# A change to a kernel

A Trainium2 kernel in raw Bass. Each change is traced through the code before it is run; then its result is given, and at the end why.

## The inputs

From the reference program:

~~~python
kernel_name = 'mk_seq_postln_d2_jaxref_r8_1ad02a'
~~~

The reference program's inputs, by name, type and shape:

~~~text
L0_attn_x: float32 [4, 512, 256]
L0_attn_Wq: float32 [256, 256]
L0_attn_Wk: float32 [256, 256]
L0_attn_Wv: float32 [256, 256]
L0_attn_Wo: float32 [256, 256]
L0_attn_Wb: float32 [256, 16]
L0_ffn_amp_w: float32 [256, 256]
L0_ffn_amp_b: float32 [256]
L0_ffn_ph_w: float32 [256, 256]
L0_ffn_ph_b: float32 [256]
L0_ffn_ent_w: float32 [2, 256, 1024]
L0_ffn_ent_b: float32 [2, 1024]
L0_ffn_ent_pw: float32 [2, 1024, 256]
L0_ffn_ent_pb: float32 [2, 256]
L0_ffn_path_w: float32 [2, 2, 256, 256]
L0_ffn_path_b: float32 [2, 2, 256]
L0_ffn_phase: float32 [2, 2, 256]
L0_ffn_ln3_g: float32 [2, 256]
L0_ffn_ln3_b: float32 [2, 256]
L0_ffn_ln4_g: float32 [2, 256]
L0_ffn_ln4_b: float32 [2, 256]
L1_attn_c_attn_w: float32 [288, 256]
L1_attn_c_attn_b: float32 [288]
L1_attn_c_proj_w: float32 [256, 256]
L1_attn_c_proj_b: float32 [256]
L1_ffn_Wg: float32 [256, 8]
L1_ffn_W: float32 [8, 256, 256]
L1_ffn_b: float32 [8, 256]
~~~

## The kernel

This version passes the check below. Parts that the changes do not touch are left out, as marked.

~~~python
from contextlib import ExitStack
import numpy as np
import concourse.bass as bass
from concourse import mybir
ALU = mybir.AluOpType
ACT = mybir.ActivationFunctionType
AX = mybir.AxisListType
F32 = mybir.dt.float32
BF16 = mybir.dt.bfloat16
P = 128
B, N, D, H = 4, 512, 256, 16
HD = D // H
KD = D // P
R = 32
NT = N // R
G4 = 4
NG = NT // G4
HG = H // 4
CH = 16
# ... lines 20 to 30 left out
    def sem(name):
        held.append(nc.alloc_semaphore(prefix + name))
        return held[-1]
    return sem
def bcast(ap, dims):
    return bass.AP(tensor=ap.tensor, offset=ap.offset, ap=[list(ap.ap[0])] + [list(d) for d in dims])
def rows_bcast(dram, offset, n):
    return bass.AP(tensor=dram.tensor, offset=dram.offset + offset, ap=[[0, P], [1, n]])
def phase_qkv(nc, g):
    with ExitStack() as ctx:
        sb = lambda n, s, d=F32: ctx.enter_context(nc.sbuf_tensor(n, s, d))
        sem = semaphores(nc, ctx, "")
# ... lines 43 to 61 left out
        ps = g.ps
# ... lines 63 to 65 left out
        def _(sp):
            for b in range(B):
                sp.dma_start(g.X[R * b:R * b + R, :, :], x_d[b].rearrange("(c i) d -> i c d", i=R)).then_inc(ld_x, 16)
            sp.dma_start(g.idf[:, :], g.ident_d).then_inc(ld_c, 16)
# ... lines 70 to 82 left out
        def _(act):
            for j, wd in enumerate((g.Wq, g.Wk, g.Wv)):
                act.dma_start(w[:, :, j * D:(j + 1) * D], wd.rearrange("(k p) n -> p k n", p=P)).then_inc(ld_w, 16)
# ... lines 86 to 104 left out
            for q in range(NG + 1):
# ... lines 106 to 109 left out
                if q < NG:
                    act.wait_ge(v_sb, (q + 1) * G4)
                    gs = slice(q * G4, (q + 1) * G4)
                    nc.scalar.activation(g.beta[:, gs, :], g.beta[:, gs, :], ACT.Exp, scale=-1.0).then_inc(bexp, 1)
# ... lines 114 to 119 left out
                if q < NG:
                    act.wait_ge(ss_ok, q + 1)
                    act.wait_ge(pad_ok, 5)
                    nc.scalar.activation(ss[:, :, :], ss[:, :, :], ACT.Sqrt, bias=g.eps[:, 1:2]).then_inc(rs_ok, 1)
        @block.vector
        def _(dve):
            nc.vector.memset(g.eps[:, 0:1], EPS_LN).then_inc(pad_ok, 1)
            nc.vector.memset(g.eps[:, 1:2], EPS_L2).then_inc(pad_ok, 1)
# ... lines 128 to 130 left out
            def evac(c):
                dve.wait_ge(v_ps, c + 1)
                nc.vector.tensor_copy(g.VK[:, c, :, 0:HD], ps[:, 4 + c % 2, 0:D].rearrange("p (h e) -> p h e", h=H))
                nc.vector.tensor_copy(g.beta[:, c, :], ps[:, 4 + c % 2, D:D + H]).then_inc(v_sb, 1)
            def group(q):
                gs = slice(q * G4, (q + 1) * G4)
                rs = slice(q % 2 * G4, q % 2 * G4 + G4)
                be = g.beta[:, gs, :]
                dve.wait_ge(bexp, q + 1)
                nc.vector.tensor_scalar(be, be, 0.5, 0.5, ALU.mult, ALU.add).then_inc(beta_ok, 1)
# ... lines 141 to 148 left out
                nc.vector.tensor_tensor(t1v, qv, cv, ALU.mult).then_inc(cos_ok, 1)
                dve.wait_ge(beta_ok, 2 * q + 1)
                nc.vector.reciprocal(be, be).then_inc(beta_ok, 1)
# ... lines 152 to 154 left out
                nc.vector.tensor_reduce(ss[:, :, :], t2[:, :, D:].rearrange("p c (h e) -> p c h e", e=HD), AX.X, ALU.add).then_inc(ss_ok, 1)
                dve.wait_ge(sin_ok, 4 * (q + 1))
                dve.wait_ge(cos_ok, q + 1)
                nc.vector.tensor_tensor(qk[:, rs, D:], t1[:, :, D:], t2[:, :, D:], ALU.add).then_inc(rot_ok, 1)
                dve.wait_ge(rs_ok, 2 * q + 1)
                nc.vector.reciprocal(ss[:, :, :], ss[:, :, :]).then_inc(rs_ok, 1)
# ... lines 161 to 163 left out
                nc.vector.tensor_tensor(qp[:, :, :, HD:2 * HD], t1v[:, :, 0:H, :], t2[:, :, 0:D].rearrange("p c (h e) -> p c h e", e=HD), ALU.add).then_inc(rot_ok, 1)
# ... lines 165 to 180 left out
        def _(pool):
            def group(q):
                gs = slice(q * G4, (q + 1) * G4)
                rs = slice(q % 2 * G4, q % 2 * G4 + G4)
# ... lines 185 to 189 left out
                nc.gpsimd.tensor_tensor(t2[:, :, D:], qk[:, rs, D:], qk[:, rs, D:], ALU.mult).then_inc(sq_ok, 1)
                for h in (0, H):
                    if h:
                        pool.wait_ge(ss_ok, q + 1)
                    for lo, hi in ((0, 8), (8, 0)):
                        sv = bcast(sinT[:, gs, lo:lo + 8], [[HD, G4], [0, H], [1, 8]])
                        nc.gpsimd.tensor_tensor(t2v[:, :, h:h + H, lo:lo + 8], qv[:, :, h:h + H, hi:hi + 8], sv, ALU.mult).then_inc(sin_ok, 1)
# ... lines 197 to 202 left out
                nc.gpsimd.tensor_tensor(kn[:, :, :, 0:HD], kv, bcast(ss[:, :, :], [[H, G4], [1, H], [0, HD]]), ALU.mult).then_inc(kn_ok, 1)
                pool.wait_ge(kn_ok, q + 1)
                pool.wait_ge(beta_ok, 2 * q + 2)
                nc.gpsimd.tensor_tensor(g.KBP[:, gs, :, HD:2 * HD], kn[:, :, :, 0:HD], bcast(g.beta[:, gs, :], [[H, G4], [1, H], [0, HD]]), ALU.mult).then_inc(kb_ok, 1)
# ... lines 207 to 260 left out
def phase_delta(nc, g):
    ps = g.ps
    UW = g.KT
    NV, NB2 = 3, 2 * NT
    with ExitStack() as both:
        sb = lambda n, s, d=F32: both.enter_context(nc.sbuf_tensor(n, s, d))
        VA = sb("v_new", [P, NV, H, 2 * HD])
        IS = sb("eye_and_state", [P, 2, B, 2, 2, HD])
# ... lines 269 to 271 left out
def delta_blocks(nc, g, ps, UW, VA, IS, eye, minus, half):
    with ExitStack() as ctx:
        sb = lambda n, s, d=F32: ctx.enter_context(nc.sbuf_tensor(n, s, d))
        sem = semaphores(nc, ctx, "")
# ... lines 276 to 290 left out
        def diagonal(copy, c, b):
            r = slice(R * b, R * b + R)
            src = ps[r, 4 * (c % 2):4 * (c % 2) + 4, :].rearrange("p j (q m) -> p j q m", q=HG)[:, :, :, R * b:R * b + R].rearrange("p j q (f m) -> p j q f m", f=2)
# ... lines 294 to 296 left out
        def load_blocks(eng, q, hf):
            eng.wait_ge(gram_st[q], 16)
            for b in range(B):
                p0 = 2 * NT * b + 8 * q + hf
                src = bass.AP(tensor=g.gram_d.tensor, offset=((R * b + CH * hf) * NT + 4 * q) * 2 * CH * H + hf * CH * H,
                              ap=[[2 * CH * H, 4], [NT * 2 * CH * H, CH], [1, CH * H]])
                eng.dma_start(L[p0:p0 + 7:2, :, :, :].rearrange("p j h i -> p j (h i)"), src).then_inc(l_ok, 16)
        def load_inverse(eng, n, hf):
# ... lines 305 to 309 left out
            for b in range(B):
                r0, p0 = R * b + CH * hf, 2 * NT * b + 4 * n + hf
                src = bass.AP(tensor=g.inv_d.tensor, offset=p0 * CH * CH * H, ap=[[CH * H, CH], [2 * CH * CH * H, 2], [1, CH * H]])
                eng.dma_start(TD[n % ND][r0:r0 + CH, :, 2 * b + hf, :, :].rearrange("p c h i -> p c (h i)"), src).then_inc(td_ld[n % ND], 16)
# ... lines 314 to 338 left out
        def _(dve):
# ... lines 340 to 344 left out
            for j in range(CH - 1):
# ... lines 346 to 354 left out
                nc.vector.tensor_tensor(t, a, tj, ALU.mult).then_inc(t_step, 1)
                dve.wait_ge(t_step, 2 * j + 1)
                nc.vector.tensor_tensor(ti, ti, t, ALU.subtract).then_inc(t_step, 1)
# ... lines 358 to 377 left out
        def _(pool):
# ... lines 379 to 386 left out
            for f in range(2):
                for q in range(2):
                    nc.gpsimd.tensor_copy(IS[:, f, :, :, q, :], bcast(eye[:, :], [[0, B], [HD, 2], [1, HD]])).then_inc(start_ok, 1)
            pool.wait_ge(bh_ok, 1)
            pool.wait_ge(l_ok, 16 * 2 * B * NQ)
            for j0, j1 in zip(LA, LA[1:] + [CH]):
                lj = L[:, j0:j1, :, :].rearrange("p j h i -> p (j h) i")
                nc.gpsimd.tensor_tensor(lj, lj, bcast(bh[:, j0:j1, :], [[1, (j1 - j0) * H], [0, CH]]), ALU.mult).then_inc(la_ok, 1)
# ... lines 395 to 398 left out
        def _(sp):
            sp.wait_ge(g.beta_st, 16)
            for b in range(B):
                for hf in range(2):
                    src = bass.AP(tensor=g.beta_d.tensor, offset=(R * b + CH * hf) * NT * H, ap=[[H, NT], [NT * H, CH], [1, H]])
                    p0 = 2 * NT * b + hf
                    sp.dma_start(bl[p0:p0 + 2 * NT - 1:2, :, :], src).then_inc(bl_ok, 16)
# ... lines 406 to 418 left out
def delta_scan(nc, g, ps, UW, VA, IS, minus, half, NV, NB2):
    with ExitStack() as ctx:
        sem = semaphores(nc, ctx, "")
# ... lines 422 to 453 left out
        def _(dve):
            for s in range(1, NB2):
                for f in range(2):
# ... lines 457 to 459 left out
                    for j in range(2):
                        st = IS[:, f, :, j, :, :].rearrange("p b q e -> p b (q e)")
                        nc.vector.scalar_tensor_tensor(out=st, in0=ps[:, 4 * f:4 * f + 4, 2 * HD * j:2 * HD * (j + 1)], scalar=minus[:, j:j + 1], in1=st,
                                                       op0=ALU.mult, op1=ALU.add).then_inc(is_ok[f], 1)
        @block.scalar
        def _(act):
            for s in range(NB2):
                for f in range(2):
# ... lines 468 to 470 left out
                    nc.scalar.activation(VA[:, s % NV, 8 * f:8 * f + 8, 0:HD].rearrange("p (q x j) e -> p q x j e", q=2, x=2),
                                         ps[:, 4 * f:4 * f + 2, VO:2 * VO].rearrange("p x (q j e) -> p q x j e", q=2, j=2), ACT.Copy,
                                         scale=half[:, s % 2:s % 2 + 1]).then_inc(vn_ok[f], 1)
# ... lines 474 to 509 left out
def phase_attention(nc, g, name, OT, QT, KT, streamed, max_row, va):
    with ExitStack() as ctx:
        sb = lambda n, s, d=F32: ctx.enter_context(nc.sbuf_tensor(f"{name}_{n}", s, d))
        sem = semaphores(nc, ctx, f"{name}_")
        ps = g.ps
# ... lines 515 to 596 left out
        def _(dve):
            nc.vector.memset(mx[:, :, :, :], 0.0).then_inc(zero_ok, 1)
            dve.wait_ge(zero_ok, 1)
            for n, (G, u) in enumerate(ROW_ORDER):
# ... lines 601 to 611 left out
                else:
                    if G >= 2:
                        dve.wait_ge(e_ps, 2 * UNITS * (G - 1))
                    nc.vector.tensor_tensor(QM[:, G % 2, :], QT(b, gq), ps[:, row_bank(G, UNITS, 0), :], ALU.add).then_inc(row_ok, 1)
        @block.scalar
        def _(act):
# ... lines 618 to 621 left out
            for G in range(NGRP):
                for u in range(UNITS):
                    for i in range(2):
# ... lines 625 to 628 left out
                        nc.scalar.activation(PT[:, G % 2, 2 * (u % 2) + i, o:o + w], ps[:, e_bank(G, u, i), 0:w], ACT.Exp, scale=SCALE).then_inc(x_ok, 1)
# ... lines 630 to 642 left out
class LayerNorm:
    def __init__(self, nc, ctx, name, eps):
        self.nc = nc
        sb = lambda n, s: ctx.enter_context(nc.sbuf_tensor(f"{name}_{n}", s, F32))
        sem = semaphores(nc, ctx, f"{name}_")
        self.eps = eps
        self.st, self.mv, self.sd, self.rs = sb("stats", [P, 4, 6]), sb("mean_var", [P, 4, 2]), sb("std", [P, 4, 1]), sb("rstd", [P, 4, 1])
        self.nm, self.nm_ok = sb("neg_mean_rstd", [P, 4, 1]), sem("neg_mean_rstd_ok")
        self.st_ok, self.mv_ok, self.sd_ok, self.rs_ok, self.y_ok = sem("stats_ok"), sem("mean_var_ok"), sem("std_ok"), sem("rstd_ok"), sem("normalized")
    def stats(self, dve, n, x):
        nc, s = self.nc, n % 4
        if n >= 4:
            dve.wait_ge(self.y_ok, n - 3)
        nc.vector.bn_stats(self.st[:, s, :], x).then_inc(self.st_ok, 1)
    def mean_var(self, dve, n):
        dve.wait_ge(self.st_ok, n + 1)
        self.nc.vector.bn_aggr(self.mv[:, n % 4, :], self.st[:, n % 4, :]).then_inc(self.mv_ok, 1)
    def std(self, act, n):
        act.wait_ge(self.mv_ok, n + 1)
        if n >= 4:
            act.wait_ge(self.rs_ok, n - 3)
        self.nc.scalar.activation(self.sd[:, n % 4, :], self.mv[:, n % 4, 1:2], ACT.Sqrt, bias=self.eps).then_inc(self.sd_ok, 1)
    def rstd(self, dve, n):
        dve.wait_ge(self.sd_ok, n + 1)
        self.nc.vector.reciprocal(self.rs[:, n % 4, :], self.sd[:, n % 4, :]).then_inc(self.rs_ok, 1)
    def shift(self, dve, n):
        s = n % 4
        dve.wait_ge(self.rs_ok, n + 1)
        self.nc.vector.scalar_tensor_tensor(out=self.nm[:, s, :], in0=self.mv[:, s, 0:1], scalar=-1.0, in1=self.rs[:, s, :],
                                            op0=ALU.mult, op1=ALU.mult).then_inc(self.nm_ok, 1)
    def apply_act(self, act, n, out, x):
        s = n % 4
        act.wait_ge(self.nm_ok, n + 1)
        self.nc.scalar.activation(out, x, ACT.Identity, scale=self.rs[:, s, :], bias=self.nm[:, s, :]).then_inc(self.y_ok, 1)
    def apply(self, dve, n, out, x):
        s = n % 4
        dve.wait_ge(self.rs_ok, n + 1)
        self.nc.vector.tensor_scalar(out, x, self.mv[:, s, 0:1], self.rs[:, s, :], ALU.subtract, ALU.mult).then_inc(self.y_ok, 1)
def phase_out_proj(nc, g, name, OT, load_w, bias):
    with ExitStack() as ctx:
        sb = lambda n, s, d=F32: ctx.enter_context(nc.sbuf_tensor(f"{name}_{n}", s, d))
        sem = semaphores(nc, ctx, f"{name}_")
        ps = g.ps
# ... lines 686 to 688 left out
        o_ps, rec_ok, on_ok, t_ps, t_sb, y_ps, u_ok, b_ok = (sem("rows_psum"), sem("inv_sum_ok"), sem("heads_ok"), sem("headsT_psum"), sem("headsT_sbuf"),
                                                           sem("proj_psum"), sem("residual_added"), sem("bias_added"))
        w_ld = sem("w_loaded")
        ln = LayerNorm(nc, ctx, name, g.eps[:, 0:1])
# ... lines 693 to 698 left out
        def _(pe):
            def rows(c):
                if c >= 2:
                    pe.wait_ge(on_ok, c - 1)
                for q in range(HG):
                    last = nc.tensor.transpose(ps[:, c % 2, q * P:(q + 1) * P], OT[:, q, c, :], g.idf[:, :])
                last.then_inc(o_ps, 1)
            def headsT(c):
# ... lines 707 to 709 left out
                for k in range(KD):
                    last = nc.tensor.transpose(ps[:, 2 + c % 2, k * P:(k + 1) * P], on[:, c % 2, k * P:(k + 1) * P], g.idf[:, :])
                last.then_inc(t_ps, 1)
            def project(c):
# ... lines 714 to 716 left out
                if c >= 2:
                    pe.wait_ge(u_ok, c - 1)
                for k in range(KD):
                    last = nc.tensor.matmul(ps[:, 4 + c % 2, 0:D], onT[:, c % 2, k, :], W[:, k, :], start=(k == 0), stop=(k == KD - 1))
                last.then_inc(y_ps, 1)
# ... lines 722 to 730 left out
        def _(dve):
            def heads(c):
                dve.wait_ge(o_ps, c + 1)
                if c >= 2:
                    dve.wait_ge(t_ps, c - 1)
                v = ps[:, c % 2, :].rearrange("p (h e) -> p h e", h=H)
                nc.vector.reciprocal(rec[:, c % 2, :], v[:, :, HD]).then_inc(rec_ok, 1)
                dve.wait_ge(rec_ok, c + 1)
                nc.vector.tensor_tensor(on[:, c % 2, :].rearrange("p (h e) -> p h e", h=H), v[:, :, 0:HD],
                                        bcast(rec[:, c % 2, :], [[1, H], [0, HD]]), ALU.mult).then_inc(on_ok, 1)
            def residual(c):
                dve.wait_ge(y_ps, c + 1)
                if bias is not None:
                    dve.wait_ge(b_ok, c + 1)
                nc.vector.tensor_tensor(g.X[:, c, :], g.X[:, c, :], ps[:, 4 + c % 2, 0:D], ALU.add).then_inc(u_ok, 1)
            for c in range(NT + 4):
                if 4 <= c:
                    ln.rstd(dve, c - 4)
                if 2 <= c < NT + 2:
                    residual(c - 2)
                if c < NT:
                    heads(c)
                if 2 <= c < NT + 2:
                    dve.wait_ge(u_ok, c - 1)
                    ln.stats(dve, c - 2, g.X[:, c - 2, :])
                if 4 <= c:
                    ln.apply(dve, c - 4, g.X[:, c - 4, :], g.X[:, c - 4, :])
                if 2 <= c < NT + 2:
                    ln.mean_var(dve, c - 2)
        @block.scalar
        def _(act):
            for c in range(NT):
                act.wait_ge(t_ps, c + 1)
                if c >= 2:
                    act.wait_ge(y_ps, c - 1)
                nc.scalar.copy(onT[:, c % 2, :, :], ps[:, 2 + c % 2, 0:KD * P].rearrange("p (k m) -> p k m", k=KD)).then_inc(t_sb, 1)
                if c >= 3:
                    ln.std(act, c - 3)
            for c in range(NT - 3, NT):
                ln.std(act, c)
        @block.gpsimd
        def _(pool):
            if bias is not None:
                for c in range(NT):
                    nc.gpsimd.tensor_tensor(g.X[:, c, :], g.X[:, c, :], bias[:, :], ALU.add).then_inc(b_ok, 1)
def alloc_ffn_weights(nc, g, ctx):
    F4 = 4 * D
    sb = lambda n, s: ctx.enter_context(nc.sbuf_tensor(f"wt_{n}", s, F32))
    g.ew, g.epw, g.eb = sb("ent_w", [P, 2, KD, F4]), sb("ent_pw", [P, 2, F4 // P, D]), sb("ent_b", [2 * F4 // P, P])
    g.pw, g.ph, g.pb = sb("path_w", [P, 2, 2, KD, D]), sb("phase", [P, 2, 4 * D]), sb("path_b", [P, 4 * D])
def load_ffn_weights(sp, g):
    d = g.d
    sp.dma_start(g.ph[:, 0, :], rows_bcast(d["L0_ffn_phase"], 0, 4 * D)).then_inc(g.phase_ld, 16)
    for l in range(2):
        sp.dma_start(g.ew[:, l, :, :], d["L0_ffn_ent_w"][l].rearrange("(k p) n -> p k n", p=P)).then_inc(g.ffn_ld, 16)
        sp.dma_start(g.epw[:, l, :, :], d["L0_ffn_ent_pw"][l].rearrange("(k p) n -> p k n", p=P)).then_inc(g.ffn_ld, 16)
        for q in range(2):
            sp.dma_start(g.pw[:, l, q, :, :], d["L0_ffn_path_w"][l, q].rearrange("(k p) n -> p k n", p=P)).then_inc(g.ffn_ld, 16)
    sp.dma_start(g.eb[:, :], d["L0_ffn_ent_b"].rearrange("l (k p) -> (l k) p", p=P)).then_inc(g.ffn_ld, 16)
    sp.dma_start(g.pb[:, :], rows_bcast(d["L0_ffn_path_b"], 0, 4 * D)).then_inc(g.ffn_ld, 16)
    sp.dma_start(g.Wap[:, :, 0:D], d["L0_ffn_amp_w"].rearrange("(k p) n -> p k n", p=P)).then_inc(g.ffn_ld, 16)
    sp.dma_start(g.Wap[:, :, D:], d["L0_ffn_ph_w"].rearrange("(k p) n -> p k n", p=P)).then_inc(g.ffn_ld, 16)
    sp.dma_start(g.bap[:, 0:D], rows_bcast(d["L0_ffn_amp_b"], 0, D)).then_inc(g.ffn_ld, 16)
    sp.dma_start(g.bap[:, D:], rows_bcast(d["L0_ffn_ph_b"], 0, D)).then_inc(g.ffn_ld, 16)
# ... lines 795 to 802 stand in the diff
    with ExitStack() as ctx:
        sb = lambda n, s, d=F32: ctx.enter_context(nc.sbuf_tensor(f"wt_{n}", s, d))
        sem = semaphores(nc, ctx, f"wt_")
# ... lines 806 to 818 stand in the diff
            n = [0]
            def step(ins):
# ... lines 821 to 826 stand in the diff
            step(nc.vector.tensor_scalar(kk[:, :], kk[:, :], MAGIC, None, ALU.add))
            step(nc.vector.tensor_scalar(kk[:, :], kk[:, :], -MAGIC, None, ALU.add))
            c1 = 6.28125
            c2 = float((np.array([2 * PI - c1], np.float32).view(np.uint32) & np.uint32(0xFFFFF000)).view(np.float32)[0])
            c3 = 2 * PI - c1 - c2
            for cc in (c1, c2, c3):
                step(nc.vector.scalar_tensor_tensor(out=p0, in0=kk[:, :], scalar=-cc, in1=p0, op0=ALU.mult, op1=ALU.add))
            step(nc.vector.tensor_scalar(p0, p0, 3.1415925, -3.1415925, ALU.min, ALU.max))
            step(nc.vector.scalar_tensor_tensor(out=p1, in0=p0, scalar=-1.0, in1=p0, op0=ALU.mult, op1=ALU.min))
            step(nc.vector.tensor_scalar(p1, p1, PI / 2, None, ALU.add))
            dve.wait_ge(sin_ok, 1)
            step(nc.vector.tensor_tensor(p0, p0, p1, ALU.add))
            dve.wait_ge(ld, 16 * NLD)
            for l in range(2):
                mod = [p0[:, (2 * l + q) * D:(2 * l + q + 1) * D] for q in range(2)]
# ... lines 842 to 855 stand in the diff
            nc.scalar.activation(ph[:, :, :], ph[:, :, :], ACT.Sin).then_inc(sin_ok, 1)
            for i in range(2 * KF + 1):
                act.wait_ge(tp, i + 1)
                if i < 2 * KF:
                    l, k = i // KF, i % KF
                    nc.scalar.copy(ewT[:, l, k, :], ps[:, i % 4, 0:D]).then_inc(te, 1)
                else:
                    nc.scalar.copy(ebT[:, :], ps[:, i % 4, 0:2 * KF]).then_inc(te, 1)
        @block.tensor
        def _(pe):
            pe.wait_ge(ld, 16 * NLD)
            for i in range(2 * KF + 1):
                if i >= 4:
                    pe.wait_ge(te, i - 3)
                if i < 2 * KF:
                    l, k = i // KF, i % KF
                    for m in range(KD):
                        last = nc.tensor.transpose(ps[:, i % 4, m * P:(m + 1) * P], ew[:, l, m, k * P:(k + 1) * P], g.idf[:, :])
                else:
# ... lines 875 to 890 stand in the diff
        sem = semaphores(nc, ctx, f"ffn_")
        ps = g.ps
# ... lines 893 to 906 stand in the diff
        @block.tensor
        def _(pe):
            def xpose(n):
                if n >= 2:
                    pe.wait_ge(t_sb, n - 1)
                if n < NT:
# ... lines 913 to 922 stand in the diff
            def dense(n):
                pe.wait_ge(t_sb, n + 1)
                if n < NT:
                    if n >= 2:
                        pe.wait_ge(z_ok, n - 1)
                    for k in range(KD):
                        last = nc.tensor.matmul(ps[:, 2 + n % 2, :], xT[:, n % 4, k, :], g.Wap[:, k, :], start=(k == 0), stop=(k == KD - 1))
                    last.then_inc(z_ps, 1)
                else:
                    m = n - NT
                    if m >= 4:
                        pe.wait_ge(u_ok, m - 3)
                    for k in range(KD):
                        last = nc.tensor.matmul(ps[:, 4 + m % 4, 0:D], xT[:, n % 4, k, :], g.Wst[:, m // NT, k, :], start=(k == 0), stop=(k == KD - 1))
                    last.then_inc(y_ps, 1)
            xpose(0)
            for n in range(NT + NH):
                if n + 1 < NT + NH and n != NT - 1:
                    xpose(n + 1)
                dense(n)
                if n == NT - 1:
                    xpose(NT)
        @block.scalar
        def _(act):
            def evac(n):
                act.wait_ge(t_ps, n + 1)
                if 4 <= n < NT + 4:
                    act.wait_ge(z_ps, n - 3)
# ... lines 951 to 959 stand in the diff
                gs = slice(q * G4, (q + 1) * G4)
                act.wait_ge(z_ok, (q + 1) * G4)
                nc.scalar.activation(Z[:, gs, 0:D], Z[:, gs, 0:D], ACT.Sigmoid).then_inc(sg_ok, 1)
                nc.scalar.activation(Z[:, gs, D:], Z[:, gs, D:], ACT.Tanh).then_inc(sg_ok, 1)
            act.wait_ge(c_ok, 1)
            for q in range(NG):
                gs = slice(q * G4, (q + 1) * G4)
# ... lines 967 to 982 stand in the diff
            for n in range(NT):
                dve.wait_ge(z_ps, n + 1)
                nc.vector.tensor_tensor(Z[:, n, :], ps[:, 2 + n % 2, :], g.bap[:, :], ALU.add).then_inc(z_ok, 1)
            for q in range(NG):
                gs = slice(q * G4, (q + 1) * G4)
                dve.wait_ge(sg_ok, 2 * (q + 1))
                nc.vector.tensor_scalar(Z[:, gs, D:], Z[:, gs, D:], 3.1415925, None, ALU.mult).then_inc(ar_ok, 1)
                dve.wait_ge(ar_ok, 2 * q + 1)
# ... lines 991 to 1026 stand in the diff
                gs = slice(q * G4, (q + 1) * G4)
# ... lines 1028 to 1056 stand in the diff
    for j in range(2):
        sp.dma_start(g.ca[:, j, :], w[j * P:(j + 1) * P, :]).then_inc(g.l1_ld, 16)
    sp.dma_start(g.ca[0:2 * HD, 2, :], w[D:NO, :]).then_inc(g.l1_ld, 16)
    sp.dma_start(g.cp[:, :, :], d["L1_attn_c_proj_w"].rearrange("(k p) n -> p k n", p=P)).then_inc(g.l1_ld, 16)
    cb = d["L1_attn_c_attn_b"]
    sp.dma_start(g.qk_bias[:, :], g.slot_one_d).then_inc(g.l1_ld, 16)
    sp.wait_ge(g.l1_ld, 16 * 5)
    for j in range(4):
        for x in range(HG + 1):
            o = HD * (4 * x + j) if x < HG else D
            sp.dma_start(g.qk_bias[SLOT * j:SLOT * j + HD, x:x + 1], bass.AP(tensor=cb.tensor, offset=o, ap=[[1, HD], [1, 1]])).then_inc(g.l1_ld, 16)
    sp.dma_start(g.v_bias[:, :], rows_bcast(cb, D + HD, HD)).then_inc(g.l1_ld, 16)
    sp.dma_start(g.cpb[:, :], rows_bcast(d["L1_attn_c_proj_b"], 0, D)).then_inc(g.l1_ld, 16)
L1_LOADS = 5 + 4 * (HG + 1) + 2
def phase_l1_qkv(nc, g):
    with ExitStack() as ctx:
        sb = lambda n, s, d=F32: ctx.enter_context(nc.sbuf_tensor(f"l1q_{n}", s, d))
        sem = semaphores(nc, ctx, f"l1q_")
        ps = g.ps
# ... lines 1076 to 1079 left out
        pad_ok, w_ps, w_sb, t_ps, t_sb, q_ps, q_sb, v_ps, v_ok, one = (
# ... lines 1081 to 1084 left out
        def _(pe):
            pe.wait_ge(ld, 16 * L1_LOADS)
            for j in range(5):
# ... lines 1088 to 1090 left out
                for k in range(KD):
                    src = ca[0:n, j, k * P:(k + 1) * P] if j < 3 else cp[:, j - 3, k * P:(k + 1) * P]
                    last = nc.tensor.transpose(ps[:, j % 2, k * P:k * P + n], src, g.idf[0:n, 0:n])
                last.then_inc(w_ps, 1)
            for c in range(NT):
                if c >= 2:
                    pe.wait_ge(t_sb, c - 1)
                for k in range(KD):
                    last = nc.tensor.transpose(ps[:, 2 + c % 2, k * P:(k + 1) * P], g.X[:, c, k * P:(k + 1) * P], g.idf[:, :])
                last.then_inc(t_ps, 1)
# ... lines 1101 to 1116 left out
        def _(act):
            act.wait_ge(pad_ok, 1)
            for j in range(5):
                act.wait_ge(w_ps, j + 1)
                src = ps[:, j % 2, 0:KD * P].rearrange("p (k m) -> p k m", k=KD)
                if j < 2:
                    nc.scalar.copy(wq[:, :, 2 * j:2 * j + 2, :, 0:HD].rearrange("p k x j e -> p k (x j) e"), src.rearrange("p k (h e) -> p k h e", e=HD)).then_inc(w_sb, 1)
                elif j == 2:
                    nc.scalar.copy(wq[:, :, HG, :, 0:HD], bass.AP(tensor=src.tensor, offset=src.offset, ap=[list(src.ap[0]), [P, KD], [0, 4], [1, HD]]))
                    nc.scalar.copy(wv[:, :, :], src[:, :, HD:2 * HD]).then_inc(w_sb, 2)
                else:
                    nc.scalar.copy(g.cpT[:, :, (j - 3) * P:(j - 2) * P], src).then_inc(w_sb, 1)
            for c in range(NT):
                act.wait_ge(t_ps, c + 1)
                nc.scalar.copy(xT[:, :, :, c * R:(c + 1) * R], ps[:, 2 + c % 2, 0:KD * P].rearrange("p (k b i) -> p k b i", k=KD, b=B)).then_inc(t_sb, 1)
            for u in range(NU):
# ... lines 1133 to 1135 left out
                nc.scalar.activation(dst, ps[:, 4 + u % 2, :], ACT.Identity, bias=g.qk_bias[:, x:x + 1]).then_inc(q_sb, 1)
        @block.vector
        def _(dve):
# ... lines 1139 to 1142 left out
            nc.vector.tensor_tensor(g.VA1[:, :, 0:HD], ps[:, 6, 0:16 * HD].rearrange("p (t e) -> p t e", e=HD), bcast(vb[:, :], [[0, 16], [1, HD]]), ALU.add).then_inc(v_ok, 1)
def phase_moe(nc, g):
    with ExitStack() as ctx:
        sb = lambda n, s, d=F32: ctx.enter_context(nc.sbuf_tensor(f"moe_{n}", s, d))
        sem = semaphores(nc, ctx, f"moe_")
        ps = g.ps
# ... lines 1149 to 1154 left out
        NB = 4
        acc = sb("acc", [P, NB, D])
        or_ok, t_ps, t_sb, l_ps, gt, ex_ok, cb_ok, ct_ps, ct_sb, b_ps, y_ps, a_ok = (
            sem("order_ok"), sem("xT_psum"), sem("xT_sbuf"), sem("logits_psum"), sem("gate_steps"), sem("exps_ok"), sem("combine_ok"),
            sem("combineT_psum"), sem("combineT_sbuf"), sem("bias_psum"), sem("expert_psum"), sem("accumulated"))
        st = g.out_stored
        ln = LayerNorm(nc, ctx, "moeln", g.eps[:, 0:1])
# ... lines 1162 to 1166 left out
        def _(sp):
            for c in range(NT):
                sp.wait_ge(ln.y_ok, c + 1)
                for b in range(B):
                    sp.dma_start(g.out[b, c * R:(c + 1) * R, :], g.X[R * b:R * b + R, c, :]).then_inc(st, 16)
            sp.wait_ge(st, 16 * B * NT)
        @block.tensor
        def _(pe):
            def experts(c):
                for e2 in range(NE2):
# ... lines 1177 to 1185 left out
                    last.then_inc(y_ps, 1)
# ... lines 1187 to 1190 left out
            for c in range(NT):
                if c >= 2:
                    pe.wait_ge(t_sb, c - 1)
                for k in range(KD):
                    last = nc.tensor.transpose(ps[:, c % 2, k * P:(k + 1) * P], g.X[:, c, k * P:(k + 1) * P], g.idf[:, :])
                last.then_inc(t_ps, 1)
# ... lines 1197 to 1205 left out
            for q in range(NG):
                if q >= 2:
                    pe.wait_ge(ct_sb, q - 1)
                for j in range(G4):
                    last = nc.tensor.transpose(ps[0:E, q % 2, j * P:(j + 1) * P], cb[:, q * G4 + j, :], g.idf[:, :])
# ... lines 1211 to 1217 left out
        def _(act):
            for c in range(NT):
                act.wait_ge(t_ps, c + 1)
# ... lines 1221 to 1226 left out
            for c in range(NT):
                ln.std(act, c)
# ... lines 1229 to 1233 left out
        def _(dve):
            per_tile = lambda t: bcast(t[:, :], [[1, NT], [0, E]])
# ... lines 1236 to 1238 left out
            nc.vector.tensor_reduce(mxl[:, :], lg[:, :, :], AX.X, ALU.max).then_inc(gt, 1)
            dve.wait_ge(gt, 2)
            nc.vector.tensor_tensor(lg[:, :, :], lg[:, :, :], per_tile(mxl), ALU.subtract).then_inc(gt, 1)
            dve.wait_ge(gt, 3)
            dve.wait_ge(or_ok, E)
            nc.vector.scalar_tensor_tensor(out=rk[:, :, :], in0=lg[:, :, :], scalar=0.0, in1=bcast(order[:, :], [[0, NT], [1, E]]),
                                           op0=ALU.is_equal, op1=ALU.mult).then_inc(gt, 1)
            dve.wait_ge(gt, 4)
            nc.vector.tensor_reduce(first[:, :], rk[:, :, :], AX.X, ALU.max).then_inc(gt, 1)
# ... lines 1248 to 1250 left out
            nc.vector.tensor_reduce(sm[:, :], pr[:, :, :], AX.X, ALU.add).then_inc(gt, 1)
            dve.wait_ge(gt, 7)
            nc.vector.reciprocal(sm[:, :], sm[:, :]).then_inc(gt, 1)
            dve.wait_ge(gt, 8)
            nc.vector.tensor_tensor(cb[:, :, :], rk[:, :, :], per_tile(sm), ALU.mult).then_inc(cb_ok, 1)
            dve.wait_ge(cb_ok, 1)
            def add(c):
                s = c % NB
                dve.wait_ge(b_ps, c + 1)
                if c >= NB:
                    dve.wait_ge(ln.y_ok, c - NB + 1)
                nc.vector.tensor_tensor(acc[:, s, :], g.X[:, c, :], ps[:, c % 2, 0:D], ALU.add).then_inc(a_ok, 1)
                for e in range(E):
                    n = c * NE2 + e // 2
                    if e % 2 == 0:
                        dve.wait_ge(y_ps, n + 1)
                    dve.wait_ge(a_ok, NA * c + e + 1)
                    nc.vector.scalar_tensor_tensor(out=acc[:, s, :], in0=ps[:, YB[n % len(YB)], (e % 2) * D:(e % 2 + 1) * D], scalar=cb[:, c, e:e + 1],
                                                   in1=acc[:, s, :], op0=ALU.mult, op1=ALU.add).then_inc(a_ok, 1)
                dve.wait_ge(a_ok, NA * (c + 1))
                ln.stats(dve, c, acc[:, s, :])
            def normalize(c):
                ln.rstd(dve, c)
                ln.apply(dve, c, g.X[:, c, :], acc[:, c % NB, :])
            for c in range(NT):
                add(c)
                ln.mean_var(dve, c)
                if c:
                    normalize(c - 1)
            normalize(NT - 1)
def program(nc, g, upto=99):
    with ExitStack() as ctx:
        sb = lambda n, s, d=F32: ctx.enter_context(nc.sbuf_tensor(n, s, d))
        g.ps = ctx.enter_context(nc.psum_tensor("psum", [P, 8, 512], F32))
        g.out_stored = ctx.enter_context(nc.semaphore("output_stored"))
        g.X = sb("x_rows", [P, NT, D])
        g.idf = sb("identity", [P, P])
        g.forever = ctx
        g.eps = sb("epsilons", [P, 2])
# ... lines 1290 to 1297 left out
        with ExitStack() as c2:
            sb2 = lambda n, s, d=F32: c2.enter_context(nc.sbuf_tensor(n, s, d))
            g.VK = sb2("v_and_k_rows", [P, NT, H, 2 * HD])
            g.KBP = sb2("kb_slot_rows", [P, NT, H, SLOT])
            g.KT = sb2("kT", [P, HG, NT, P])
            g.beta = sb2("beta", [P, NT, H])
# ... lines 1304 to 1309 left out
        g.ca, g.cp, g.cpb = sb("c_attn", [P, 3, D]), sb("c_proj", [P, KD, D]), sb("c_proj_b", [P, D])
        g.qk_bias, g.v_bias = sb("qk_bias", [P, HG + 1]), sb("v_bias", [P, HD])
        g.l1_ld, g.ffn_ld, g.phase_ld = (ctx.enter_context(nc.semaphore(n)) for n in ("l1_params_loaded", "ffn_params_loaded", "ffn_phase_loaded"))
        with ExitStack() as c2:
            OT = c2.enter_context(nc.sbuf_tensor("l0_heads_out", [P, HG, NT, P], F32))
            with g.ring:
                phase_attention(nc, g, "l0", OT, lambda b, gq: g.QS[:, b % g.NS, gq, :], lambda b, gq: g.KS[:, b % g.NS, gq, :], True, 0,
                                lambda b, kb, h: g.VN[:, b, kb, 32 * h:32 * h + 32])
            sb2 = lambda n, s, d=F32: c2.enter_context(nc.sbuf_tensor(n, s, d))
# ... lines 1319 to 1325 stand in the diff
                if sp is not None:
                    sp.dma_start(Wo[:, :, :], g.Wo.rearrange("(k p) n -> p k n", p=P)).then_inc(s, 16)
                    load_ffn_weights(sp, g)
                return Wo
            with raw_weights:
                phase_out_proj(nc, g, "l0p", OT, load_wo, None)
                if upto <= 3:
                    return
                phase_weights(nc, g)
# ... lines 1335 to 1339 left out
        with ExitStack() as c2:
            sb2 = lambda n, s, d=F32: c2.enter_context(nc.sbuf_tensor(n, s, d))
            OT = sb2("l1_heads_out", [P, HG, NT, P])
            g.cpT, g.VA1 = sb2("c_projT", [P, KD, D]), sb2("v1_rows", [P, B * 4, 2 * HD])
# ... lines 1344 to 1348 left out
            def load_cp(sp, s):
                if sp is not None:
                    sp.sem_inc(s, 16)
# ... lines 1352 to 1402 left out
~~~

## The check

Each version is built for the chip and then run in the instruction-level simulator with its race detector on. The run must end, and the outputs must be finite and agree with the reference within bounds. A version can fail by a data race, a semaphore race, a deadlock, NaN or inf, wrong values, a read of memory that it has not written, or a refusal by the build. The simulator fills memory that was never written with NaN and refuses most reads of bytes that still belong to an earlier tile.

## Change 1, to the kernel above

~~~diff
--- before.py
+++ after.py
@@ -795,8 +795,13 @@
     for l in range(2):
         sp.dma_start(g.bst[:, 2 * l, :], rows_bcast(d["L0_ffn_ent_pb"], l * D, D)).then_inc(g.ffn_ld, 16)
         for s, (gm, bt) in enumerate((("ln3_g", "ln3_b"), ("ln4_g", "ln4_b"))):
-            sp.dma_start(g.gam[:, 2 * l + s, :], rows_bcast(d["L0_ffn_" + gm], l * D, D)).then_inc(g.ffn_ld, 16)
-            sp.dma_start(g.bet[:, 2 * l + s, :], rows_bcast(d["L0_ffn_" + bt], l * D, D)).then_inc(g.ffn_ld, 16)
+            for x, n in enumerate((gm, bt)):
+                if 2 * l + s < 3:
+                    for k in range(KD):
+                        src = bass.AP(tensor=d["L0_ffn_" + n].tensor, offset=l * D + k * P, ap=[[1, P], [1, 1]])
+                        sp.dma_start(g.gb_col[:, x, 2 * l + s, k:k + 1], src).then_inc(g.ffn_ld, 16)
+                else:
+                    sp.dma_start(g.gb_last[:, x, :], rows_bcast(d["L0_ffn_" + n], l * D, D)).then_inc(g.ffn_ld, 16)
 def phase_weights(nc, g):
     F4 = 4 * D
     KF = F4 // P
@@ -806,13 +811,15 @@
         ps = g.ps
         ew, epw, eb, pw, ph, pb = g.ew, g.epw, g.eb, g.pw, g.ph, g.pb
         ewT, ebT, kk = sb("ent_wT", [P, 2, KF, D]), sb("ent_bT", [P, 2 * KF]), sb("turns", [P, 4 * D])
+        wm, bm = sb("weight_means", [P, 4, KD]), sb("bias_means", [P, 4])
         ld, ldp = g.ffn_ld, g.phase_ld
         mod_st, sin_ok, tp, te, wp, we = (sem("modulation"), sem("sines"), sem("transposed"), sem("evacuated"), sem("product"), sem("product_out"))
+        raw, bb_ps = [sem(f"raw_weights{s}") for s in range(4)], [sem(f"beta_product{s}") for s in range(4)]
         block = ctx.enter_context(nc.Block())
         @block.sync
         def _(sp):
             load_l1_qkv(sp, g)
-        NLD = 8 + 6 + 10
+        NLD = 8 + 6 + 16
         @block.vector
         def _(dve):
             p0, p1 = ph[:, 0, :], ph[:, 1, :]
@@ -821,6 +828,23 @@
                 n[0] += 1
                 ins.then_inc(mod_st, 1)
                 dve.wait_ge(mod_st, n[0])
+            def fold(s):
+                w, b = g.Wst[:, s, :, :], g.bst[:, s, :]
+                if s:
+                    dve.wait_ge(bb_ps[s], 1)
+                    step(nc.vector.tensor_tensor(b, b, ps[:, s, 0:D], ALU.add))
+                nc.vector.tensor_reduce(wm[:, s, :], w, AX.X, ALU.add).then_inc(mod_st, 1)
+                n[0] += 1
+                step(nc.vector.tensor_reduce(bm[:, s:s + 1], b, AX.X, ALU.add))
+                nc.vector.tensor_scalar(wm[:, s, :], wm[:, s, :], 1.0 / D, None, ALU.mult).then_inc(mod_st, 1)
+                n[0] += 1
+                step(nc.vector.tensor_scalar(bm[:, s:s + 1], bm[:, s:s + 1], 1.0 / D, None, ALU.mult))
+                for k in range(KD):
+                    if s:
+                        nc.vector.tensor_scalar(w[:, k, :], w[:, k, :], wm[:, s, k:k + 1], g.gb_col[:, 0, s - 1, k:k + 1], ALU.subtract, ALU.mult)
+                    else:
+                        nc.vector.tensor_scalar(w[:, k, :], w[:, k, :], wm[:, s, k:k + 1], None, ALU.subtract)
+                nc.vector.tensor_scalar(b, b, bm[:, s:s + 1], None, ALU.subtract)
             dve.wait_ge(ldp, 16)
             MAGIC = 12582912.0
             step(nc.vector.tensor_scalar(kk[:, :], p0, 1.0 / (2 * PI), None, ALU.mult))
@@ -842,14 +866,22 @@
                 for q in range(2):
                     step(nc.vector.tensor_tensor(pw[:, l, q, :, :], pw[:, l, q, :, :], bcast(mod[q], [[0, KD], [1, D]]), ALU.mult))
                 step(nc.vector.tensor_tensor(g.Wst[:, 2 * l + 1, :, :], pw[:, l, 0, :, :], pw[:, l, 1, :, :], ALU.add))
+                for k in range(KD):
+                    wd = g.Wst[:, 2 * l + 1, k, k * P:(k + 1) * P]
+                    nc.vector.tensor_tensor(wd, wd, g.idf[:, :], ALU.add).then_inc(raw[2 * l + 1], 1)
             step(nc.vector.tensor_tensor(pb[:, :], pb[:, :], p0, ALU.mult))
             for l in range(2):
                 step(nc.vector.tensor_tensor(g.bst[:, 2 * l + 1, :], pb[:, 2 * l * D:(2 * l + 1) * D], pb[:, (2 * l + 1) * D:(2 * l + 2) * D], ALU.add))
             for l in range(2):
                 dve.wait_ge(wp, 3 * l + 3)
                 for k in range(KD):
-                    nc.vector.tensor_copy(g.Wst[:, 2 * l, k, :], ps[:, 4 + k, 0:D]).then_inc(we, 1)
-                nc.vector.tensor_tensor(g.bst[:, 2 * l, :], g.bst[:, 2 * l, :], ps[:, 6, 0:D], ALU.add).then_inc(we, 1)
+                    nc.vector.tensor_copy(g.Wst[:, 2 * l, k, :], ps[:, 4 + k, 0:D]).then_inc(raw[2 * l], 1)
+                step(nc.vector.tensor_tensor(g.bst[:, 2 * l, :], g.bst[:, 2 * l, :], ps[:, 6, 0:D], ALU.add))
+                nc.vector.sem_inc(we, 1)
+                dve.wait_ge(raw[2 * l], 2)
+                dve.wait_ge(raw[2 * l + 1], 2)
+                fold(2 * l)
+                fold(2 * l + 1)
         @block.scalar
         def _(act):
             act.wait_ge(mod_st, 9)
@@ -875,16 +907,25 @@
                     last = nc.tensor.transpose(ps[:, i % 4, 0:2 * KF], eb[:, :], g.idf[0:2 * KF, 0:2 * KF])
                 last.then_inc(tp, 1)
             pe.wait_ge(te, 2 * KF + 1)
+            def beta_product(s):
+                pe.wait_ge(raw[s], 2)
+                for k in range(KD):
+                    last = nc.tensor.matmul(ps[:, s, 0:D], bcast(g.gb_col[:, 1, s - 1, k:k + 1], [[0, P]]), g.Wst[:, s, k, :],
+                                            start=(k == 0), stop=(k == KD - 1))
+                last.then_inc(bb_ps[s], 1)
             for l in range(2):
                 if l:
-                    pe.wait_ge(we, 3)
+                    pe.wait_ge(we, 1)
                 for m in range(KD):
                     for k in range(KF):
-                        last = nc.tensor.matmul(ps[:, 4 + m, 0:D], ewT[:, l, k, m * P:(m + 1) * P], epw[:, l, k, :], start=(k == 0), stop=(k == KF - 1))
-                    last.then_inc(wp, 1)
+                        nc.tensor.matmul(ps[:, 4 + m, 0:D], ewT[:, l, k, m * P:(m + 1) * P], epw[:, l, k, :], start=(k == 0), stop=False)
+                    nc.tensor.matmul(ps[:, 4 + m, m * P:(m + 1) * P], g.idf[:, :], g.idf[:, :], start=False, stop=True).then_inc(wp, 1)
                 for k in range(KF):
                     last = nc.tensor.matmul(ps[:, 6, 0:D], bcast(ebT[:, l * KF + k:l * KF + k + 1], [[0, P]]), epw[:, l, k, :], start=(k == 0), stop=(k == KF - 1))
                 last.then_inc(wp, 1)
+                if l:
+                    beta_product(2 * l)
+                beta_product(2 * l + 1)
 def phase_ffn(nc, g):
     with ExitStack() as ctx:
         sb = lambda n, s, d=F32: ctx.enter_context(nc.sbuf_tensor(f"ffn_{n}", s, d))
@@ -893,14 +934,14 @@
         ST = 4
         xT = sb("xT", [P, 4, KD, P])
         Z = sb("amp_phase", [P, NT, 2 * D])
-        Hh = sb("h_rows", [P, NT, D])
+        U = sb("u_rows", [P, NT, D])
         tb = sb("cos_arg", [P, 2, G4, D])
-        NB = 6
-        hb = sb("residual", [P, NB, D])
         pih = sb("half_pi", [P, 1])
+        st, mv, sd, rs = sb("stats", [P, 4, 6]), sb("mean_var", [P, 4, 2]), sb("std", [P, 4, 1]), sb("rstd", [P, ST, NT])
         t_ps, t_sb, z_ps, z_ok, sg_ok, ar_ok, sn_ok, h0_ok, c_ok = (sem("xT_psum"), sem("xT_sbuf"), sem("z_psum"), sem("z_rows"), sem("sigmoid_tanh"),
                                                                   sem("sine_args"), sem("sines"), sem("h_sum"), sem("const"))
-        hb_ok, y_ps, u_ok, sc_ok, h_ok, fx_ok = (sem("h_plus_bias"), sem("y_psum"), sem("u_ok"), sem("scaled"), sem("h_ok"), sem("x_plus_h"))
+        y_ps, u_ok, st_ok, mv_ok, sd_ok, r_ok, hz_ok, xb_ok, fx_ok = (sem("y_psum"), sem("u_ok"), sem("stats_ok"), sem("mean_var_ok"), sem("std_ok"), sem("rstd_ok"),
+                                                                      sem("h_rows"), sem("x_plus_beta"), sem("x_plus_h"))
         ln = LayerNorm(nc, ctx, "ffnln", g.eps[:, 0:1])
         block = ctx.enter_context(nc.Block())
         NH = ST * NT
@@ -913,10 +954,10 @@
                     src = g.X[:, n, :]
                 elif n < 2 * NT:
                     pe.wait_ge(h0_ok, 2 * ((n - NT) // G4 + 1))
-                    src = Hh[:, n - NT, :]
+                    src = U[:, n - NT, :]
                 else:
-                    pe.wait_ge(h_ok, n - 2 * NT + 1)
-                    src = Hh[:, n % NT, :]
+                    pe.wait_ge(u_ok, n - 2 * NT + 1)
+                    src = U[:, n % NT, :]
                 for k in range(KD):
                     last = nc.tensor.transpose(ps[:, n % 2, k * P:(k + 1) * P], src[:, k * P:(k + 1) * P], g.idf[:, :])
                 last.then_inc(t_ps, 1)
@@ -951,9 +992,11 @@
                 elif n >= NT + 4:
                     act.wait_ge(y_ps, n - NT - 3)
                 nc.scalar.copy(xT[:, n % 4, :, :], ps[:, n % 2, 0:KD * P].rearrange("p (k m) -> p k m", k=KD)).then_inc(t_sb, 1)
-            def normalize(m):
-                x = hb[:, m % NB, :] if m < NH else g.X[:, m - NH, :]
-                ln.apply_act(act, m, x, x)
+            def std(m):
+                act.wait_ge(mv_ok, m + 1)
+                if m >= 4:
+                    act.wait_ge(r_ok, m - 3)
+                nc.scalar.activation(sd[:, m % 4, :], mv[:, m % 4, 1:2], ACT.Sqrt, bias=g.eps[:, 0:1]).then_inc(sd_ok, 1)
             for n in range(NT):
                 evac(n)
             for q in range(NG):
@@ -967,16 +1010,20 @@
                 act.wait_ge(ar_ok, 2 * (q + 1))
                 nc.scalar.activation(Z[:, gs, D:], Z[:, gs, D:], ACT.Sin).then_inc(sn_ok, 1)
                 nc.scalar.activation(tb[:, q % 2, :, :], tb[:, q % 2, :, :], ACT.Sin, bias=pih[:, 0:1]).then_inc(sn_ok, 1)
-            for n in range(NT, NT + NH):
-                evac(n)
-                if n >= NT + 3:
-                    ln.std(act, n - NT - 3)
-                if n >= NT + 4:
-                    normalize(n - NT - 4)
-            for m in range(NH - 3, NH + NT):
-                ln.std(act, m)
-                normalize(m - 1)
-            normalize(NH + NT - 1)
+            for m in range(NH + 3):
+                if m < NH:
+                    evac(NT + m)
+                if 3 <= m:
+                    std(m - 3)
+                if m >= NH - NT + 6:
+                    ln.std(act, m - (NH - NT + 6))
+                if m >= NH - NT + 7:
+                    c = m - (NH - NT + 7)
+                    ln.apply_act(act, c, g.X[:, c, :], g.X[:, c, :])
+            for c in range(NT - 3, NT):
+                ln.std(act, c)
+                ln.apply_act(act, c - 1, g.X[:, c - 1, :], g.X[:, c - 1, :])
+            ln.apply_act(act, NT - 1, g.X[:, NT - 1, :], g.X[:, NT - 1, :])
         @block.vector
         def _(dve):
             nc.vector.memset(pih[:, :], PI / 2).then_inc(c_ok, 1)
@@ -991,36 +1038,56 @@
                 if q >= 2:
                     dve.wait_ge(h0_ok, 2 * (q - 1))
                 nc.vector.scalar_tensor_tensor(out=tb[:, q % 2, :, :], in0=Z[:, gs, D:], scalar=-1.0, in1=Z[:, gs, D:], op0=ALU.mult, op1=ALU.min).then_inc(ar_ok, 1)
-            def residual(m):
+            def stage(m):
+                s, c = m // NT, m % NT
+                dve.wait_ge(y_ps, m + 1)
+                y = ps[:, 4 + m % 4, 0:D]
+                if s == 0:
+                    nc.vector.tensor_tensor(U[:, c, :], y, g.bst[:, s, :], ALU.add).then_inc(u_ok, 1)
+                else:
+                    dve.wait_ge(r_ok, m - NT + 1)
+                    nc.vector.scalar_tensor_tensor(out=U[:, c, :], in0=y, scalar=rs[:, s - 1, c:c + 1], in1=g.bst[:, s, :], op0=ALU.mult, op1=ALU.add).then_inc(u_ok, 1)
+            def stats(m):
+                dve.wait_ge(u_ok, m + 1)
+                if m >= 4:
+                    dve.wait_ge(mv_ok, m - 3)
+                nc.vector.bn_stats(st[:, m % 4, :], U[:, m % NT, :]).then_inc(st_ok, 1)
+            def mean_var(m):
+                dve.wait_ge(st_ok, m + 1)
+                if m >= 4:
+                    dve.wait_ge(sd_ok, m - 3)
+                nc.vector.bn_aggr(mv[:, m % 4, :], st[:, m % 4, :]).then_inc(mv_ok, 1)
+            def rstd(m):
+                dve.wait_ge(sd_ok, m + 1)
+                nc.vector.reciprocal(rs[:, m // NT, m % NT:m % NT + 1], sd[:, m % 4, :]).then_inc(r_ok, 1)
+            def last_rows(c):
+                dve.wait_ge(r_ok, NH - NT + c + 1)
+                nc.vector.scalar_tensor_tensor(out=U[:, c, :], in0=U[:, c, :], scalar=rs[:, ST - 1, c:c + 1], in1=g.gb_last[:, 0, :], op0=ALU.mult, op1=ALU.mult).then_inc(hz_ok, 1)
+            for m in range(NH + 8):
                 if m < NH:
-                    dve.wait_ge(y_ps, m + 1)
-                    dve.wait_ge(hb_ok, m + 1)
-                    nc.vector.tensor_tensor(hb[:, m % NB, :], hb[:, m % NB, :], ps[:, 4 + m % 4, 0:D], ALU.add).then_inc(u_ok, 1)
-            def stats(m):
+                    stage(m)
+                if 3 <= m < NH + 3:
+                    rstd(m - 3)
                 if m < NH:
-                    dve.wait_ge(u_ok, m + 1)
-                    ln.stats(dve, m, hb[:, m % NB, :])
-                else:
-                    dve.wait_ge(fx_ok, m - NH + 1)
-                    ln.stats(dve, m, g.X[:, m - NH, :])
-            def scale(m):
+                    stats(m)
+                c = m - (NH - NT) - 3
+                if 0 <= c < NT:
+                    last_rows(c)
+                c = m - (NH - NT) - 7
+                if 0 <= c:
+                    ln.rstd(dve, c)
+                c = m - (NH - NT) - 5
+                if 0 <= c < NT:
+                    dve.wait_ge(fx_ok, c + 1)
+                    ln.stats(dve, c, g.X[:, c, :])
                 if m < NH:
-                    dve.wait_ge(ln.y_ok, m + 1)
-                    dve.wait_ge(t_ps, NT + m + 1)
-                    nc.vector.tensor_tensor(Hh[:, m % NT, :], hb[:, m % NB, :], g.gam[:, m // NT, :], ALU.mult).then_inc(sc_ok, 1)
-            for m in range(NH + NT + 2):
-                if m < NH + NT:
-                    residual(m)
-                if m >= 2:
-                    ln.rstd(dve, m - 2)
-                if m < NH + NT:
-                    stats(m)
-                if m >= 2:
-                    ln.shift(dve, m - 2)
-                if m >= 3:
-                    scale(m - 3)
-                if m < NH + NT:
-                    ln.mean_var(dve, m)
+                    mean_var(m)
+                c = m - (NH - NT) - 7
+                if 0 <= c:
+                    ln.shift(dve, c)
+                c = m - (NH - NT) - 5
+                if 0 <= c < NT:
+                    ln.mean_var(dve, c)
         @block.gpsimd
         def _(pool):
             for q in range(NG):
@@ -1028,29 +1095,14 @@
                 pool.wait_ge(sn_ok, 2 * (q + 1))
                 nc.gpsimd.tensor_tensor(tb[:, q % 2, :, :], tb[:, q % 2, :, :], Z[:, gs, D:], ALU.add).then_inc(h0_ok, 1)
                 pool.wait_ge(h0_ok, 2 * q + 1)
-                nc.gpsimd.tensor_tensor(Hh[:, gs, :], tb[:, q % 2, :, :], Z[:, gs, 0:D], ALU.mult).then_inc(h0_ok, 1)
-            def add_bias(m):
-                if m >= NB:
-                    pool.wait_ge(sc_ok, m - NB + 1)
-                if m < NT:
-                    pool.wait_ge(h0_ok, 2 * (m // G4 + 1))
-                else:
-                    pool.wait_ge(h_ok, m - NT + 1)
-                nc.gpsimd.tensor_tensor(hb[:, m % NB, :], Hh[:, m % NT, :], g.bst[:, m // NT, :], ALU.add).then_inc(hb_ok, 1)
-            def add_beta(m):
-                pool.wait_ge(sc_ok, m + 1)
-                nc.gpsimd.tensor_tensor(Hh[:, m % NT, :], Hh[:, m % NT, :], g.bet[:, m // NT, :], ALU.add).then_inc(h_ok, 1)
-            def final_sum(c):
-                pool.wait_ge(h_ok, NH - NT + c + 1)
-                nc.gpsimd.tensor_tensor(g.X[:, c, :], g.X[:, c, :], Hh[:, c, :], ALU.add).then_inc(fx_ok, 1)
-            for m in range(NB - 1):
-                add_bias(m)
-            for m in range(NH):
-                add_beta(m)
-                if m + NB - 1 < NH:
-                    add_bias(m + NB - 1)
-                if m >= NH - NT:
-                    final_sum(m - (NH - NT))
+                nc.gpsimd.tensor_tensor(U[:, gs, :], tb[:, q % 2, :, :], Z[:, gs, 0:D], ALU.mult).then_inc(h0_ok, 1)
+            pool.wait_ge(t_ps, NT)
+            for c in range(NT):
+                nc.gpsimd.tensor_tensor(g.X[:, c, :], g.X[:, c, :], g.gb_last[:, 1, :], ALU.add).then_inc(xb_ok, 1)
+            for c in range(NT):
+                pool.wait_ge(hz_ok, c + 1)
+                pool.wait_ge(xb_ok, c + 1)
+                nc.gpsimd.tensor_tensor(g.X[:, c, :], g.X[:, c, :], U[:, c, :], ALU.add).then_inc(fx_ok, 1)
 def load_l1_qkv(sp, g):
     d, NO = g.d, D + 2 * HD
     w = d["L1_attn_c_attn_w"]
@@ -1319,7 +1371,7 @@
             Wo = sb2("l0_wo", [P, KD, D])
             g.Wap, g.bap = sb2("w_amp_phase", [P, KD, 2 * D]), sb2("b_amp_phase", [P, 2 * D])
             g.Wst, g.bst = sb2("w_stages", [P, 4, KD, D]), sb2("b_stages", [P, 4, D])
-            g.gam, g.bet = sb2("ln_gamma", [P, 4, D]), sb2("ln_beta", [P, 4, D])
+            g.gb_col, g.gb_last = sb2("ln_gamma_beta_columns", [P, 2, 3, KD]), sb2("last_gamma_beta", [P, 2, D])
             raw_weights = ExitStack()
             alloc_ffn_weights(nc, g, raw_weights)
             def load_wo(sp, s):
~~~

### Trace

**1. Hunks in order.**
- Loader: `g.gam`/`g.bet` row loads become `g.gb_col` column loads for stages 0 to 2 and `g.gb_last` rows for stage 3, all on `ffn_ld`.
- `phase_weights` head: new `wm`, `bm`, semaphores `raw[0..3]`, `bb_ps[0..3]`, and `NLD` of 30.
- `fold(s)`: a stage's weights are centred and scaled by the previous gamma. It reads PSUM bank s.
- DVE tail: the identity is added to path weights, `we` is raised by `sem_inc`, and `fold` is called.
- PE: identity matmuls go into banks 4 and 5, and `beta_product` into banks 1 to 3.
- `phase_ffn`: `Hh`/`hb` are replaced by `U`, with `st`, `mv`, `sd`, `rs` beside it. All four engine loops are rewritten.
- Allocation: two [P,4,D] tensors are replaced by smaller ones.

**2. Loads.** Does 16 match the number of DMAs? For l=0 there is 1 for `bst`, 2·KD=4 for s=0 and 4 for s=1, giving 9. For l=1 there are 1+4+2=7. The sum is 16. The column source `ap=[[1, P], [1, 1]]` names rows k·128+p and lands in column k. Both DVE and PE wait `16 * NLD`, so every gamma and beta byte is present before its first reader.

**3. Weights, first trip (l=0).** The identity additions to `Wst[:,1]` follow a `step`, so the earlier write has completed, and `raw[1]` reaches 2. PE fills banks 4, 5 and 6, raising `wp` to 3. DVE copies banks 4 and 5, raising `raw[0]` to 2, then steps the bias from bank 6. `nc.vector.sem_inc(we, 1)` is a sequencer instruction. Could it run while a bank copy is still reading? The preceding `step` waits for the bias operation's completion, and that operation follows both copies on VectorE's strict FIFO with its pipeline drain. `fold(0)` has no PE reader to respect. `fold(1)` waits `bb_ps[1]`, which PE raises after `pe.wait_ge(raw[s], 2)`; `raw[1]` is already 2. There is no cycle here.

**4. Second trip (l=1).** PE passes `we` 1, refills banks 4 to 6 and raises `wp` to 6. `beta_product(2)` waits for `raw[2]`=2, which the DVE copies supply without needing `bb_ps[2]` first. `beta_product(3)` has its `raw[3]` from earlier. Banks 1 to 3 were last read by ScalarE evacuations, and `pe.wait_ge(te, 2 * KF + 1)` closes that use. Inside `fold`, the first of each pair of operations raises `mod_st` without a wait, but the `step` after it waits for the full count, so `wm` and `bm` have landed before they are used.

**5. Identity by matmul.** Is the quarter-bank `start=False` write legal as an accumulation? The k=0 matmul started the bank over 0:D, so the bits are set for columns m·128 to m·128+127 and the matmul adds. Row m·128+p gains 1 at the same column, which is the residual. Setting `stop=True` on only half of the columns has no hardware effect, by the Trainium skill's PSUM page. The skill does not say how the simulator treats it.

**6. Algebra.** With h = z·gamma + beta, h(W+I)+b equals rstd·(U·gammaW) + betaW + b. The code takes the row mean before multiplying by gamma, and the beta product reads W before `fold` rewrites it. `gb_col` uses index s-1 in both places. `last_rows` applies rstd and the last gamma, and Pool adds the last beta to X. The values agree.

**7. U hazards.** NT=512//32=16, ST=4, NH=64. Take stage(20): s=1, c=4. It overwrites U[4] after y_ps ≥ 21, which follows the transpose n=36 through `t_sb`. It waits r_ok ≥ 5, and rstd(4) ran at trip 7. Stats of m=4 read U[4] at trip 4 and fed that rstd through `mv_ok` and `sd_ok`. Transpose n=36 itself needs u_ok ≥ 5. All orders hold.

**8. X hazards.** Pool waits `t_ps` 16 before adding beta, so the transposes of X have finished. Its second addition waits `hz_ok` and `xb_ok`, and `ln.stats` waits `fx_ok`. No unordered pair appears.

**9. Slots of four.** `stats` waits mv_ok m-3, `mean_var` waits sd_ok m-3, and `std` waits r_ok m-3. Each frees the slot of m-4. In `ln`, `stats(c)` waits y_ok c-3, and `rstd(c)` and `shift(c)` come two trips later, so the rstd and neg-mean slots are free as well.

**10. ScalarE loop by hand.** `range(NH + 3)` gives m=0..66. `std` covers 0..63. `ln.std` starts at m=54 with index 0 and reaches 12 at m=66. The tail loop runs `ln.std` for 13, 14 and 15. `ln.apply_act` runs 0..11, then 12, 13, 14 and finally 15. The total number of increments to `ln.sd_ok` is therefore 16.

**11. DVE loop by hand.** `for m in range(NH + 8)` gives m=0..71.
- m=0: `stage(0)`, `stats(0)`, `mean_var(0)`.
- m=51: `last_rows(0)` waits r_ok ≥ 49, and rstd(48) has just been issued.
- m=53: `ln.stats(0)`.
- m=55: c=0, `ln.rstd(0)`, then `ln.shift(0)`. ScalarE's `ln.std(0)` stands at its trip 54 and can proceed.
- m=70: c=70-48-7=15, `ln.rstd(15)` waits sd_ok ≥ 16, which is met.
- m=71: c=71-48-7=16.

Does a guard drop c=16? The line is `if 0 <= c:` with no upper bound, unlike `if 0 <= c < NT:` for `last_rows`, `ln.stats` and `ln.mean_var`. So `ln.rstd(dve, 16)` is issued, and its `dve.wait_ge(self.sd_ok, n + 1)` asks for 17.

**12. Can anything raise `ffnln` `sd_ok` to 17?** Only `LayerNorm.std` increments it, once per call, and step 10 counts 16 calls. This instance owns its own prefixed semaphores. ScalarE's stream ends with `ln.apply_act(act, NT - 1, ...)`. The wait can never be met, so VectorE never leaves the block and later phases cannot proceed.

**13. Do earlier waits cycle first?** At trip m, DVE's `rstd(m-3)` needs ScalarE `std(m-3)`, which needs DVE's mean_var of trip m-3. ScalarE's `apply_act(m-55)` needs the DVE shift of trip m, which comes after waits that ScalarE has already served in that trip. `ln.stats(c)` at trip c+53 needs `apply_act(c-4)`, at ScalarE trip c+51 or in its tail. The flow reaches trip 71.

**14. Weighing.** Space shrinks, the new operands are fp32 in SBUF or one PSUM input, and no race was found. The one certain fault, met on every schedule, is the extra trip m=71, where `ln.rstd` waits for 17 against 16 increments. The forecast is a hang in `phase_ffn`.

Verdict before the run: it deadlocks (chance of passing: 3 in 100).

### Result

The version deadlocked.

~~~text
DeadlockException: Deadlock detected!
simulate(): machine quiescent with 7 timeline(s) still parked — deadlock:
  Core 0: DVE is stuck at I-10034 (Reciprocal, kernel.py:667): ffnln_std_ok (Sem129) is 16 and must be >= 17. Everything found on this core that adds to it has run; ACT I-9123 (Activation, kernel.py:664) is the last in program order.
  Core 0: PE is stuck at I-10127 (EventSemaphore, just after kernel.py:977): barrier_Pool_Activation_PE_DVE_SP_release (Sem97) is 0 and must be >= 1. PL I-10134 (EventSemaphore, just before kernel.py:30) would add 4, but comes 1 instruction after I-10133, where PL is stuck; 12 more instructions would add to it.
  Core 0: ACT is stuck at I-10125 (EventSemaphore, just after kernel.py:676): barrier_Pool_Activation_PE_DVE_SP_release (Sem97) is 0 and must be >= 1. PL I-10134 (EventSemaphore, just before kernel.py:30) would add 4, but comes 1 instruction after I-10133, where PL is stuck; 12 more instructions would add to it.
  Core 0: SP is stuck at I-10131 (EventSemaphore): barrier_Pool_Activation_PE_DVE_SP_release (Sem97) is 0 and must be >= 1. PL I-10134 (EventSemaphore, just before kernel.py:30) would add 4, but comes 1 instruction after I-10133, where PL is stuck; 12 more instructions would add to it.
  Core 0: PL is stuck at I-10133 (EventSemaphore, just before kernel.py:30): barrier_Pool_Activation_PE_DVE_SP_gather (Sem96) is 3 and must be >= 4. DVE I-10128 (Drain, just after kernel.py:671) would add 1, but comes 3 instructions after I-10034, where DVE is stuck; 48 more instructio
~~~

## Trying a fix

Steps 11 and 12 found this fault: DVE's parked Reciprocal is `ln.rstd(dve, 16)`, with `ffnln_std_ok` at 16 against 17. The four barrier waits follow from it; the message's last line is cut. A repair can end the loop after c=15, which drops only the empty trip.

~~~diff
--- before.py
+++ after.py
@@ -1064,5 +1064,5 @@
                 dve.wait_ge(r_ok, NH - NT + c + 1)
                 nc.vector.scalar_tensor_tensor(out=U[:, c, :], in0=U[:, c, :], scalar=rs[:, ST - 1, c:c + 1], in1=g.gb_last[:, 0, :], op0=ALU.mult, op1=ALU.mult).then_inc(hz_ok, 1)
-            for m in range(NH + 8):
+            for m in range(NH + 7):
                 if m < NH:
                     stage(m)
~~~

The last trip becomes m=70, where c is 15, so `ln.rstd` and `ln.shift` each run 16 times. `last_rows` ends at m=66 and `ln.stats` and `ln.mean_var` at m=68, so no needed work is lost. The patch adds no operation or space. The remaining risk is what the hang hid: the values of the folded weights, the partial-width identity matmul, and the phases after `phase_ffn`. Earlier waits were all served, so a pass is likely. Chance of passing: 94 in 100.

The patched version passed the check.

The pass confirms that dropping the trip at m = 70 + 1 removes the hang, and that nothing behind it fails in the simulator; the patched version was not run on a chip. The patch cures the fault and gives up nothing. The dropped trip was not literally empty, as the try has it: it issued `ln.rstd` and `ln.shift` for a row 16 that does not exist. Another place to mend is the guard `if 0 <= c:`, which could be bounded as `if 0 <= c < NT:` at both blocks. The folding and the identity matmul passed only together with the rest, so neither is proven alone.

## Why change 1 failed

The rule comes from the code and the message: a wait above the total of all increments can never be met. Before the change, `for m in range(NH + NT + 2):` with `ln.rstd(dve, m - 2)` ended at index NH + NT - 1, exactly where ScalarE's `ln.std` ended. A chip would hang too, since the Trainium skill's page on debugging hangs names unsatisfiable semaphore waits as a usual cause (not run).

The trace in hindsight. The forecast was right, and for the real cause. The deciding steps hold: step 11 with the unbounded guard, step 12 with the total, and step 10 with the count behind it. Step 1 overstates one thing: not all four engine loops are rewritten, since TensorE's `for n in range(NT + NH):` is unchanged and only the sources and one wait inside `xpose` differ. Step 6's equation drops the identity on its right side: W there has to be W+I, which is what the code folds, since the identity is added to the weights before both `beta_product` and `fold` read them. Step 13's "or in its tail" cannot occur: `ln.stats(c)` has c at most 15, so it needs at most `apply_act(11)`, which ScalarE issues at its trip 66, inside the main loop. Step 2's count of 16 loads in the rewritten loader loop, where there were 10, also recounts correctly.

The result supports step 13 too, since DVE reached the last trip without an earlier cycle. The patched version, which differs from the failing one only in the range, settles for the simulator the doubts about the identity matmul with `stop=True` and the algebra. On the chip, step 3's use of FIFO order and drain before `sem_inc` stays not run.

To carry over. When a software-pipelined loop is rewritten with blocks at different offsets, compute the index of every block on the last trip, above all one guarded only from below, and compare its wait with the total of increments on the other engine.
